# Layer-0 expert FFN: the gate/up activation path per slot tile is redistributed over the scalar, GpSimd and vector engines, with new staging buffers

A Trainium2 kernel in raw Bass, reviewed for correctness before it was run.

## The reference

~~~python
import numpy as np
import jax
import jax.numpy as jnp
def _softmax(x, axis=-1):
    return jax.nn.softmax(x, axis=axis)
def _gelu(x):
    return jax.nn.gelu(x, approximate=True)
def _silu(x):
    return jax.nn.silu(x)
def _sigmoid(x):
    return jax.nn.sigmoid(x)
def _layernorm(x, axis=-1, eps=1e-05):
    m = jnp.mean(x, axis=axis, keepdims=True)
    v = jnp.var(x, axis=axis, keepdims=True)
    return (x - m) / jnp.sqrt(v + eps)
def _scatter_add(tgt, idx, src, axis=0):
    return tgt.at[idx].add(src)
def _segment_sum(src, seg, n):
    return jax.ops.segment_sum(src, seg, n)
kernel_name = 'mk_xattn_ffn_d2_seqx_r4_0dec0f'
def setup_inputs(seed: int=0):
    np.random.seed(seed)
    _w = jnp.asarray
    def _rec_inputs():
        import jax
        import jax.numpy as jnp
        _rk = jax.random.key(seed)
        x = 7.22e-05 + 1 * jax.random.normal(jax.random.fold_in(_rk, 1), (4, 512, 512), jnp.float32)
        _lenS = 512 - jax.random.randint(jax.random.fold_in(_rk, 7), (4,), 0, max(1, 512 // 4) + 1, jnp.int32)
        _lenS2 = 512 - jax.random.randint(jax.random.fold_in(_rk, 8), (4,), 0, max(1, 512 // 4) + 1, jnp.int32)
        _ctx_1024P = jax.random.normal(jax.random.fold_in(_rk, 11), (4, 16, 256), jnp.float32)
        _ctx_1024c = jax.random.dirichlet(jax.random.fold_in(_rk, 511), 0.3 * jnp.ones((16,), jnp.float32), (4, 512))
        _ctx_1024t = jnp.einsum('bsk,bkd->bsd', _ctx_1024c, _ctx_1024P)
        _ctx_1024t = _ctx_1024t * jax.lax.rsqrt(jnp.mean(jnp.square(_ctx_1024t)) + 1e-12) * 0.953939
        ctx_1024 = 2.81802e-05 + 1.00001 * (_ctx_1024t + 0.3 * jax.random.normal(jax.random.fold_in(_rk, 611), (4, 512, 256), jnp.float32))
        return (x, ctx_1024)
    x, ctx_1024 = _rec_inputs()
    def _L0_xattn_setup():
        import jax, jax.numpy as jnp
        import numpy as np
        key = jax.random.key(seed)
        ks = jax.random.split(key, 6)
        B, L, N, C, D = (8, 128, 512, 256, 128)
        return {'teacher_logits': jax.random.normal(ks[0], (B, L, N), dtype=jnp.float32), 'teacher_features': jax.random.normal(ks[1], (B, N, C), dtype=jnp.float32), 'Wq': jax.random.normal(ks[2], (D, C), dtype=jnp.float32) * (1.0 / np.sqrt(C)), 'bq': jnp.zeros((D,), dtype=jnp.float32), 'Wk': jax.random.normal(ks[3], (D, C), dtype=jnp.float32) * (1.0 / np.sqrt(C)), 'bk': jnp.zeros((D,), dtype=jnp.float32)}
    _L0_xattn_all = _L0_xattn_setup()
    _L0_xattn_in = {k: v for k, v in _L0_xattn_all.items() if k in ('Wq', 'bq', 'Wk', 'bk')}
    del _L0_xattn_all
    def _L0_ffn_setup():
        import jax, jax.numpy as jnp
        import numpy as np
        B, T, D, F, E, K = (2, 256, 512, 192, 16, 2)
        key = jax.random.key(seed)
        k0, k1, k2, k3, k4 = jax.random.split(key, 5)
        scale = 0.02
        return {'x': jax.random.normal(k0, (B, T, D), dtype=jnp.float32), 'router_w': jax.random.normal(k1, (D, E), dtype=jnp.float32) * scale, 'gate_w': jax.random.normal(k2, (E, D, F), dtype=jnp.float32) * scale, 'up_w': jax.random.normal(k3, (E, D, F), dtype=jnp.float32) * scale, 'down_w': jax.random.normal(k4, (E, F, D), dtype=jnp.float32) * scale}
    _L0_ffn_all = _L0_ffn_setup()
    _L0_ffn_in = {k: v for k, v in _L0_ffn_all.items() if k in ('router_w', 'gate_w', 'up_w', 'down_w')}
    del _L0_ffn_all
    def _L1_xattn_setup():
        import jax, jax.numpy as jnp
        import numpy as np
        B_, L_, D_MODEL = (4, 512, 256)
        D_STATE, D_CONV, EXPAND = (16, 4, 2)
        D_INNER = EXPAND * D_MODEL
        DT_RANK = (D_MODEL + 15) // 16
        def silu(x):
            return x * jax.nn.sigmoid(x)
        key = jax.random.key(seed)
        ks = jax.random.split(key, 10)
        f32 = jnp.float32
        hidden_states = jax.random.normal(ks[0], (B_, L_, D_MODEL), dtype=f32)
        z = jax.random.normal(ks[1], (B_, D_INNER, L_), dtype=f32)
        in_proj_w = jax.random.normal(ks[2], (D_INNER, D_MODEL), dtype=f32) * 0.02
        conv_w = jax.random.normal(ks[3], (D_INNER, 1, D_CONV), dtype=f32) * 0.1
        conv_b = jax.random.normal(ks[4], (D_INNER,), dtype=f32) * 0.02
        x_proj_w = jax.random.normal(ks[5], (DT_RANK + 2 * D_STATE, D_INNER), dtype=f32) * 0.02
        dt_proj_w = jax.random.uniform(ks[6], (D_INNER, DT_RANK), dtype=f32, minval=-DT_RANK ** (-0.5), maxval=DT_RANK ** (-0.5))
        dt = jnp.exp(jax.random.uniform(ks[7], (D_INNER,), dtype=f32, minval=np.log(0.001), maxval=np.log(0.1)))
        dt_proj_b = jnp.log(jnp.expm1(dt))
        A_log = jnp.log(jnp.broadcast_to(jnp.arange(1, D_STATE + 1, dtype=f32), (D_INNER, D_STATE)))
        D = jnp.ones((D_INNER,), f32)
        return {'hidden_states': hidden_states, 'z': z, 'in_proj_w': in_proj_w, 'conv_w': conv_w, 'conv_b': conv_b, 'x_proj_w': x_proj_w, 'dt_proj_w': dt_proj_w, 'dt_proj_b': dt_proj_b, 'A_log': A_log, 'D': D}
    _L1_xattn_all = _L1_xattn_setup()
    _L1_xattn_in = {k: v for k, v in _L1_xattn_all.items() if k in ('in_proj_w', 'conv_w', 'conv_b', 'x_proj_w', 'dt_proj_w', 'dt_proj_b', 'A_log', 'D')}
    del _L1_xattn_all
    def _L1_ffn_setup():
        import jax, jax.numpy as jnp
        import numpy as np
        B, S, D = (2, 1024, 512)
        E, DFF = (8, 2048)
        TOP_K = 2
        key = jax.random.key(seed)
        ks = jax.random.split(key, 4)
        scale_in = 1.0 / np.sqrt(D)
        scale_ff = 1.0 / np.sqrt(DFF)
        return {'hidden_states': jax.random.normal(ks[0], (B, S, D), dtype=jnp.float32), 'gate_w': jax.random.normal(ks[1], (E, D), dtype=jnp.float32) * scale_in, 'w1': jax.random.normal(ks[2], (E, D, DFF), dtype=jnp.float32) * scale_in, 'b1': jnp.zeros((E, DFF), dtype=jnp.float32), 'w2': jax.random.normal(ks[3], (E, DFF, D), dtype=jnp.float32) * scale_ff, 'b2': jnp.zeros((E, D), dtype=jnp.float32)}
    _L1_ffn_all = _L1_ffn_setup()
    _L1_ffn_in = {k: v for k, v in _L1_ffn_all.items() if k in ('gate_w', 'w1', 'b1', 'w2', 'b2')}
    del _L1_ffn_all
    return {'x': x, 'ctx_1024': ctx_1024, 'L0_xattn_Wq': _L0_xattn_in['Wq'], 'L0_xattn_bq': _L0_xattn_in['bq'], 'L0_xattn_Wk': _L0_xattn_in['Wk'], 'L0_xattn_bk': _L0_xattn_in['bk'], 'L0_ffn_router_w': _L0_ffn_in['router_w'], 'L0_ffn_gate_w': _L0_ffn_in['gate_w'], 'L0_ffn_up_w': _L0_ffn_in['up_w'], 'L0_ffn_down_w': _L0_ffn_in['down_w'], 'L1_xattn_in_proj_w': _L1_xattn_in['in_proj_w'], 'L1_xattn_conv_w': _L1_xattn_in['conv_w'], 'L1_xattn_conv_b': _L1_xattn_in['conv_b'], 'L1_xattn_x_proj_w': _L1_xattn_in['x_proj_w'], 'L1_xattn_dt_proj_w': _L1_xattn_in['dt_proj_w'], 'L1_xattn_dt_proj_b': _L1_xattn_in['dt_proj_b'], 'L1_xattn_A_log': _L1_xattn_in['A_log'], 'L1_xattn_D': _L1_xattn_in['D'], 'L1_ffn_gate_w': _L1_ffn_in['gate_w'], 'L1_ffn_w1': _L1_ffn_in['w1'], 'L1_ffn_b1': _L1_ffn_in['b1'], 'L1_ffn_w2': _L1_ffn_in['w2'], 'L1_ffn_b2': _L1_ffn_in['b2']}
def reference(x, ctx_1024, L0_xattn_Wq, L0_xattn_bq, L0_xattn_Wk, L0_xattn_bk, L0_ffn_router_w, L0_ffn_gate_w, L0_ffn_up_w, L0_ffn_down_w, L1_xattn_in_proj_w, L1_xattn_conv_w, L1_xattn_conv_b, L1_xattn_x_proj_w, L1_xattn_dt_proj_w, L1_xattn_dt_proj_b, L1_xattn_A_log, L1_xattn_D, L1_ffn_gate_w, L1_ffn_w1, L1_ffn_b1, L1_ffn_w2, L1_ffn_b2):
    import jax
    import jax.numpy as jnp
    def _L0_xattn_ref(teacher_logits, teacher_features, Wq, bq, Wk, bk):
        import jax, jax.numpy as jnp
        import numpy as np
        query = jnp.einsum('bnc,dc->bnd', teacher_features, Wq) + bq
        key = jnp.einsum('bnc,dc->bnd', teacher_features, Wk) + bk
        energy = jnp.einsum('bnd,bmd->bnm', query, key)
        attention = jax.nn.softmax(energy, axis=-1)
        x_m = jnp.einsum('bln,bmn->blm', teacher_logits, attention)
        return x_m
    def _L0_ffn_ref(x, router_w, gate_w, up_w, down_w):
        import jax, jax.numpy as jnp
        import numpy as np
        B, T, D, F, E, K = (2, 256, 512, 192, 16, 2)
        scores = jnp.einsum('btd,de->bte', x, router_w).astype(jnp.float32)
        probs = jax.nn.softmax(scores, axis=-1)
        routing_weights, routing_idx = jax.lax.top_k(probs, K)
        routing_weights = routing_weights / jnp.sum(routing_weights, axis=-1, keepdims=True)
        routing_weights = routing_weights.astype(x.dtype)
        one_hot = jax.nn.one_hot(routing_idx, E, dtype=x.dtype)
        combine = jnp.einsum('btk,btke->bte', routing_weights, one_hot)
        g = jnp.einsum('btd,edf->ebtf', x, gate_w)
        u = jnp.einsum('btd,edf->ebtf', x, up_w)
        h = jax.nn.silu(g) * u
        expert_out = jnp.einsum('ebtf,efd->ebtd', h, down_w)
        out = jnp.einsum('ebtd,bte->btd', expert_out, combine)
        return out
    def _L1_xattn_ref(hidden_states, z, in_proj_w, conv_w, conv_b, x_proj_w, dt_proj_w, dt_proj_b, A_log, D):
        import jax, jax.numpy as jnp
        import numpy as np
        B_, L_, D_MODEL = (4, 512, 256)
        D_STATE, D_CONV, EXPAND = (16, 4, 2)
        D_INNER = EXPAND * D_MODEL
        DT_RANK = (D_MODEL + 15) // 16
        def silu(x):
            return x * jax.nn.sigmoid(x)
        Bsz, L, _ = hidden_states.shape
        d_inner, _, d_conv = conv_w.shape
        dt_rank = dt_proj_w.shape[1]
        d_state = A_log.shape[1]
        x = jnp.einsum('bld,ed->bel', hidden_states, in_proj_w)
        xc = jax.lax.conv_general_dilated(x, conv_w, window_strides=(1,), padding=[(d_conv - 1, 0)], feature_group_count=d_inner, dimension_numbers=('NCH', 'OIH', 'NCH'))
        x = silu(xc + conv_b[None, :, None])
        x_dbl = jnp.einsum('bdl,ed->bel', x, x_proj_w)
        dt_low, Bm, Cm = jnp.split(x_dbl, [dt_rank, dt_rank + d_state], axis=1)
        dt = jnp.einsum('brl,dr->bdl', dt_low, dt_proj_w)
        dt = jax.nn.softplus(dt + dt_proj_b[None, :, None])
        A = -jnp.exp(A_log)
        dt_t = jnp.moveaxis(dt, -1, 0)
        B_t = jnp.moveaxis(Bm, -1, 0)
        C_t = jnp.moveaxis(Cm, -1, 0)
        u_t = jnp.moveaxis(x, -1, 0)
        def step(state, inp):
            d, b, c, u = inp
            dA = jnp.exp(d[..., None] * A)
            state = state * dA + (d * u)[..., None] * b[:, None, :]
            y = jnp.einsum('bdn,bn->bd', state, c)
            return (state, y)
        state0 = jnp.zeros((Bsz, d_inner, d_state), x.dtype)
        _, ys = jax.lax.scan(step, state0, (dt_t, B_t, C_t, u_t))
        y = jnp.moveaxis(ys, 0, 2)
        y = y + D[None, :, None] * x
        y = y * silu(z)
        return jnp.swapaxes(y, 1, 2)
    def _L1_ffn_ref(hidden_states, gate_w, w1, b1, w2, b2):
        import jax, jax.numpy as jnp
        import numpy as np
        B, S, D = (2, 1024, 512)
        E, DFF = (8, 2048)
        TOP_K = 2
        b, s, d = hidden_states.shape
        x = hidden_states.reshape(-1, d)
        router_logits = x @ gate_w.T
        _, sel = jax.lax.top_k(router_logits.sum(axis=0), TOP_K)
        rw = jax.nn.softmax(router_logits[:, sel].astype(jnp.float32), axis=1)
        rw = rw.astype(x.dtype)
        w1s, b1s = (w1[sel], b1[sel])
        w2s, b2s = (w2[sel], b2[sel])
        h = jax.nn.gelu(jnp.einsum('nd,kdf->knf', x, w1s) + b1s[:, None, :])
        y = jnp.einsum('knf,kfd->knd', h, w2s) + b2s[:, None, :]
        out = jnp.einsum('nk,knd->nd', rw, y)
        return out.reshape(b, s, -1)
    x = x + _L0_xattn_ref(_layernorm(x, axis=-1), ctx_1024, L0_xattn_Wq, L0_xattn_bq, L0_xattn_Wk, L0_xattn_bk)
    x = x + _L0_ffn_ref(_layernorm(x, axis=-1), L0_ffn_router_w, L0_ffn_gate_w, L0_ffn_up_w, L0_ffn_down_w)
    x = x + _L1_xattn_ref(ctx_1024, _layernorm(x, axis=-1), L1_xattn_in_proj_w, L1_xattn_conv_w, L1_xattn_conv_b, L1_xattn_x_proj_w, L1_xattn_dt_proj_w, L1_xattn_dt_proj_b, L1_xattn_A_log, L1_xattn_D)
    x = x + _L1_ffn_ref(_layernorm(x, axis=-1), L1_ffn_gate_w, L1_ffn_w1, L1_ffn_b1, L1_ffn_w2, L1_ffn_b2)
    return x
_drawn_inputs = setup_inputs
def setup_inputs(seed=0):
    import zlib
    import numpy as np
    out = dict(_drawn_inputs(seed))
    spreads = {'L0_xattn_bq': (0.0, 0.1),
     'L0_xattn_bk': (0.0, 2.0),
     'L1_xattn_D': (1.0, 0.6),
     'L1_ffn_b1': (0.0, 0.408),
     'L1_ffn_b2': (0.0, 0.279)}
    factors = {'L0_ffn_router_w': 3.497,
     'L0_ffn_gate_w': 3.325,
     'L0_ffn_up_w': 3.277,
     'L0_ffn_down_w': 3.269,
     'L1_xattn_in_proj_w': 3.667,
     'L1_xattn_conv_w': 3.742,
     'L1_xattn_conv_b': 8.0,
     'L1_xattn_x_proj_w': 8.0,
     'L1_xattn_dt_proj_w': 8.0,
     'L1_xattn_dt_proj_b': 8.0,
     'L1_xattn_A_log': 8.0}
    for name, (base, spread) in spreads.items():
        noise = np.random.default_rng([zlib.crc32(name.encode()), seed]).standard_normal(out[name].shape)
        drawn = base * np.exp(spread * noise) if base else spread * noise
        out[name] = jnp.asarray(drawn.astype(out[name].dtype))
    for name, factor in factors.items():
        out[name] = (out[name] * factor).astype(out[name].dtype)
    return out
~~~

## The kernel before

This version passed the check below.

Parts that the change does not touch are left out, as marked.

~~~python
from contextlib import ExitStack, contextmanager
import concourse.bass as bass
from concourse import mybir
ALU = mybir.AluOpType
ACT = mybir.ActivationFunctionType
AX = mybir.AxisListType.X
F32 = mybir.dt.float32
F32R = mybir.dt.float32r
I32 = mybir.dt.int32
U32 = mybir.dt.uint32
ds = bass.ds
P = 128
EPS = 1e-5
TOP = 2
DMA = 16
PAIR = 2
WQ = 4
class Steps:
    def __init__(self, eng, sem):
        self.eng, self.sem, self.n, self.base = eng, sem, 0, 0
    def mark(self, ins):
        ins.then_inc(self.sem, 1)
# ... lines 23 to 36 left out
def build_program(nc, x, ctx, Wq, bq, Wk, bk, router_w, gate_w, up_w, down_w, in_w, conv_w, conv_b,
                  xp_w, dtp_w, dtp_b, A_log, D_skip, gate2_w, w1, b1, w2, b2, out):
    B, L, DM = x.shape
    C = ctx.shape[2]
    CK = C // P
    T = L // P
    NT = B * T
    K = DM // P
    E, _, F = gate_w.shape
    FH = F // 2
    NS = A_log.shape[1]
    DI = in_w.shape[0]
    DC = DI // P
    R = dtp_w.shape[1]
    TAPS = conv_w.shape[2]
    XD = R + 2 * NS
    E2, _, FF = w1.shape
    FT = FF // P
    SLOT_TILES = B * L * TOP // P + E
    SLOTS = SLOT_TILES * P
    NP = NS // PAIR
    UB = DC * NP
    HP = NP // 2
    GB = 2 * DC
# ... lines 61 to 64 left out
    def dram(name, shape):
        return nc.dram_tensor(name, shape, F32, kind="Internal").ap()
# ... lines 67 to 74 left out
    with top:
        def sem(name):
            return top.enter_context(nc.semaphore(name))
        def sb(stack, name, shape, dt=F32):
            return stack.enter_context(nc.sbuf_tensor(name, shape, dt))
        DA = [top.enter_context(nc.psum_tensor(f"decay{i}", [P, PAIR, L], F32)) for i in range(2)]
        PS = [DA[i // 2][:, i % 2, :] for i in range(4)]
        PS += [top.enter_context(nc.psum_tensor(f"bank{i}", [P, 512], F32))[:] for i in range(4, 8)]
        YS, TURN, UP, DOWN = PS[4:8]
# ... lines 84 to 101 left out
        DT = sb(a, "DT", [P, B, DC, L])
        DTU = sb(a, "DTU", [P, B, DC, L])
        U = sb(a, "U", [P, DC, L])
# ... lines 105 to 111 left out
        SC = sb(a, "SC", [P, NT, E])
# ... lines 113 to 118 left out
        XP = sb(s, "XP", [P, DC, L + TAPS - 1])
        XH = sb(s, "XH", [P, DC, L])
        ZZ = sb(s, "ZZ", [P, DC, L])
        ND = sb(s, "ND", [P, DC, L])
        RL = sb(s, "RL", [P, DC, L])
# ... lines 124 to 139 left out
        QKT = sb(q, "QKT", [P, 2, L])
        XNT = sb(q, "XNT", [P, K, L])
        ATT = sb(q, "ATT", [P, K, L])
        PR = sb(q, "PR", [P, T, L])
        X1A = sb(q, "X1A", [P, T, DM])
        XN1 = sb(q, "XN1", [P, T, DM])
        XN = sb(q, "XN", [P, T, DM])
        XB = sb(q, "XB", [P, T, DM])
# ... lines 148 to 154 left out
        S = [sb(m, f"S{j}", [P, PAIR, L]) for j in range(NP)]
# ... lines 156 to 161 left out
        IF = sb(r, "IF", [P, TOP, NT])
        OH = sb(r, "OH", [P, TOP, NT, E])
        MM = sb(r, "MM", [P, NT, E])
        PX = sb(r, "PX", [P, NT + 1, E])
        PO = sb(r, "PO", [P, NT, E])
        PSEL = sb(r, "PSEL", [P, TOP, NT, E])
# ... lines 168 to 176 left out
        diff = sb(r, "diff", [P, NT])
        ex = sb(r, "ex", [P, NT])
        den = sb(r, "den", [P, NT])
        iota_r = sb(r, "iota_r", [P, P])
        jq = sb(r, "jq", [P, TOP, NT])
        jqi = sb(r, "jqi", [P, TOP, NT], I32)
        jf = sb(r, "jf", [P, TOP, NT])
        rf = sb(r, "rf", [P, TOP, NT])
        row_hot = sb(r, "row_hot", [P, TOP * NT, P])
        tile_hot = sb(r, "tile_hot", [P, TOP, NT, SLOT_TILES])
        cmpj = tile_hot[:, 0].rearrange("p t j -> p (t j)").rearrange("p (j e) -> p j e", e=E)
        r.close()
        f = ExitStack()
        WGU = [sb(f, f"WGU{i}", [P, 2, K, F]) for i in range(2)]
        WD = [sb(f, f"WD{i}", [FH, 2, DM]) for i in range(2)]
        XG = [sb(f, f"XG{i}", [P, DM]) for i in range(2)]
        XGT = [sb(f, f"XGT{i}", [P, K, P]) for i in range(2)]
        gcol = [sb(f, f"gcol{i}", [P, 1], I32) for i in range(2)]
        TG = [sb(f, f"TG{i}", [P, F]) for i in range(2)]
        HH = [sb(f, f"HH{i}", [P, F]) for i in range(2)]
        HT = [sb(f, f"HT{i}", [FH, 2, P]) for i in range(2)]
        YT = sb(f, "YT", [P, DM])
        f.close()
        m.close()
        g = ExitStack()
        X1 = sb(g, "X1", [P, T, DM])
        X2 = [sb(g, f"X2_{i}", [P, T, DM]) for i in range(2)]
        X3 = sb(g, "X3", [P, T, DM])
        Y1 = sb(g, "Y1", [P, T, DM])
        Y2 = sb(g, "Y2", [P, T, DM])
        ZT = sb(g, "ZT", [P, T, DM])
        ZN3 = sb(g, "ZN3", [P, T, DM])
        XT3 = sb(g, "XT3", [P, K, L])
        vare3 = sb(g, "vare3", [P, T])
        rstd3 = sb(g, "rstd3", [P, T])
        mean3 = sb(g, "neg_mean3", [P, T])
        shift3 = sb(g, "shift3", [P, T])
        tsum = sb(g, "tsum", [P, E2])
# ... lines 215 to 231 left out
        HF = [sb(h, f"HF{i}", [P, L]) for i in range(2)]
        HFH = [sb(h, f"HFH{i}", [P, L], F32R) for i in range(2)]
        HFL = [sb(h, f"HFL{i}", [P, L], F32R) for i in range(2)]
        O = sb(h, "O", [P, T, DM])
# ... lines 236 to 238 left out
        XS = sb(h, "XS", [P, K // 2, L])
        XSH = [sb(h, f"XSH{i}", [P, K, L], F32R) for i in range(2)]
        XSL = [sb(h, f"XSL{i}", [P, K, L], F32R) for i in range(2)]
# ... lines 242 to 310 left out
        up_ready = sem("up_ready")
        tg_ready = sem("tg_ready")
        gg_ready = sem("gg_ready")
        hh_ready = sem("hh_ready")
        ht_ready = sem("ht_ready")
        ht_copied = sem("ht_copied")
        down_ready = sem("down_ready")
        yt_ready = sem("yt_ready")
        yt_stored = sem("yt_stored")
        x1_loaded = sem("x1_loaded")
        pcol_ready = sem("pcol_ready")
        y_loaded = [sem(f"y{k}_loaded") for k in range(TOP)]
        part_ready = sem("part_ready")
        x2_ready = sem("x2_ready")
        var2_ready = sem("var2_ready")
        rstd2_ready = sem("rstd2_ready")
        var3_ready = sem("var3_ready")
        rstd3_ready = sem("rstd3_ready")
        pow_done = sem("pow_done")
        zt_ready = sem("zt_ready")
        gated = sem("gated")
        gt_ready = sem("gt_ready")
        x3_ready = sem("x3_ready")
        x3_stored = sem("x3_stored")
        xn3_ready = sem("xn3_ready")
        t3_ready = sem("t3_ready")
        t3_copied = sem("t3_copied")
        xt3_stored = sem("xt3_stored")
        lg_ready = sem("lg_ready")
        lg_copied = sem("lg_copied")
        tsum_ready = sem("tsum_ready")
        lsum_ready = sem("lsum_ready")
        lidx_ready = sem("lidx_ready")
        lme_ready = sem("lme_ready")
        lexp_ready = sem("lexp_ready")
        rwf_ready = sem("rwf_ready")
        w1_head = sem("w1_head")
        w2_head = sem("w2_head")
        b2_loaded = sem("b2_loaded")
        w1_loaded = [sem(f"w1_loaded{i}") for i in range(WQ)]
# ... lines 351 to 391 left out
        NAT_LOADS, SMALL_LOADS = 3, 11
        AHEAD = 6
        ALL = B * UB
# ... lines 395 to 397 left out
        def split(j):
            us = units(j)
            ends = [i + 1 for i, u in enumerate(us) if u % HP == HP - 1 and i + 1 < len(us)]
            at = ends[0] if ends else (len(us) + 1) // 2
            return us[:at], us[at:], bool(ends)
# ... lines 403 to 406 left out
        def _(sp):
# ... lines 408 to 530 left out
            FQ = FF // WQ
# ... lines 532 to 546 left out
            for k in range(TOP):
                for i in range(WQ):
                    if k:
                        sp.wait_ge(w1_loaded[i], k * DMA)
                        sp.wait_ge(w2_loaded[i], k * DMA)
                    if k and not i:
                        sp.wait_ge(w1_head, k * DMA)
                        sp.wait_ge(w2_head, k * DMA)
# ... lines 555 to 571 left out
        def _(pool):
# ... lines 573 to 597 left out
            pool.affine_select(out=tri[:], in_=ones[:], compare_op=ALU.is_gt, fill=0.0, base=0,
                               pattern=[[1, P]], channel_multiplier=-1).then_inc(const_ready, 1)
            pool.iota(iota_j[:], pattern=[[1, SLOT_TILES]], base=0, channel_multiplier=0,
                      allow_small_or_imprecise_dtypes=True).then_inc(const_ready, 1)
            pool.iota(tokid[:], pattern=[[P, NT]], base=0, channel_multiplier=1,
                      allow_small_or_imprecise_dtypes=True).then_inc(const_ready, 1)
            pool.iota(iota_r[:], pattern=[[1, P]], base=0, channel_multiplier=0,
                      allow_small_or_imprecise_dtypes=True).then_inc(const_ready, 1)
            def dbu(b, u):
                _, c, j = place(u)
                if c == 0:
                    wait_apart(pool, bb_loaded[j], b * DMA + DMA)
                    if not isinstance(b, int):
                        pool.wait_ge(const_ready, 2)
                if not isinstance(b, int) or b or u >= NP:
                    wait_apart(pool, s_summed, b * UB + (u + 1 - NP))
                pool.tensor_tensor(S[u % NP][:], DTU[:, ds(b, 1), c, :].to_broadcast([P, PAIR, L]), Bb[j][:],
                                   ALU.mult).then_inc(dbu_ready, 1)
            def gather(j0, n):
                j = j0 + n
                pool.wait_ge(xgt_ready, j + 1)
                pool.tensor_copy(gcol[n % 2][:], slot_tok[:, ds(j, 1)]).then_inc(gcol_ready, 1)
                wait_apart(pool, gcol_ready, j + 1)
                pool.indirect_dma_start(out=XG[n % 2][:], out_offset=None, in_=xn_dram,
                                        in_offset=bass.IndirectOffsetOnAxis(ap=gcol[n % 2][:, 0:1], axis=0)
                                        ).then_inc(xg_loaded[n % 2], DMA)
            pool.wait_ge(hot_ready, 1)
            for u in range(AHEAD):
                dbu(0, u)
            pool.wait_ge(slots_ready, 1)
            gather(0, 0)
            gather(0, 1)
            for j in range(SLOT_TILES):
                for u in units(j):
                    dbu(*bu(u))
                if j + 2 < SLOT_TILES:
                    gather(0, j + 2)
            def gather_y(b, k, y, count):
                pool.tensor_copy(pcol[k][:], pos[:, k, ds(b * T, T)]).then_inc(pcol_ready, 1)
                wait_apart(pool, pcol_ready, count)
                for t in range(T):
                    pool.indirect_dma_start(
                        out=y[:, t, :], out_offset=None, in_=y_dram,
                        in_offset=bass.IndirectOffsetOnAxis(ap=pcol[k][:, t:t + 1], axis=0)).then_inc(y_loaded[k], DMA)
            def scale_and_shift(n, var, mean, rs, sh, ready, count, done):
                pool.wait_ge(ready, count)
                pool.tensor_tensor(rs[:], var[:], minus_half[:], ALU.pow).then_inc(pow_done, 1)
                pool.wait_ge(pow_done, n)
                pool.tensor_tensor(sh[:], mean[:], rs[:], ALU.mult).then_inc(done, 1)
            def norm_z(b):
                scale_and_shift(2 * b if b else 1, vare2[b % 2], means[b % 2], rstd2[b % 2], shift[b % 2],
                                var2_ready, b + 1, rstd2_ready)
            def combine_pool(b):
                if b + 2 < B:
# ... lines 652 to 684 left out
        def _(act):
            for i, (_, _, parts, dst) in enumerate(setup):
                act.wait_ge(set_t, i + 1)
                act.copy(dst, bank(4 + i % 2, parts, dst.shape[1])).then_inc(set_c, 1)
            act.wait_ge(small_loaded, SMALL_LOADS * DMA)
            act.activation(negA[:], nat_A[:], ACT.Exp).then_inc(small_ready, 1)
            act.wait_ge(small_ready, 1)
            act.mul(negA[:], negA[:], -1.0).then_inc(small_ready, 1)
            def copy_xin(b):
                for c in range(DC):
                    act.wait_ge(xin_ready, b * DC + (c + 1))
                    act.copy(XP[:, c, TAPS - 1:], PS[c][:]).then_inc(xp_ready, 1)
            def copy_t(count, dst, i):
                act.wait_ge(t_ready, count)
                act.copy(dst, PS[4 + i % 2][:].rearrange("p (k c) -> p k c", k=K)).then_inc(t_copied, 1)
            def sequence_act(b, last):
                act.wait_ge(qk_ready, b + 1)
# ... lines 702 to 717 left out
                act.wait_ge(bc_stored, b * DMA + DMA)
                act.copy(xdb[:], PS[0][0:XD, :]).then_inc(xd_copied, 1)
                for t in range(T):
                    copy_t(b * 12 + (2 * T + t + 1), XNT[:, :, t * P:(t + 1) * P], t)
# ... lines 722 to 724 left out
                act.wait_ge(abs_ready, b * DC + DC)
                act.activation(ZZ[:], ZZ[:], ACT.Exp, scale=-1.0).then_inc(z_ready, 1)
                wait_apart(act, score_ready, b + 1)
                act.copy(SC[:, ds(b * T, T), :], PS[6][:, 0:T * E].rearrange("p (t e) -> p t e", t=T)
                         ).then_inc(score_copied, 1)
                act.wait_ge(w_ready, b * 2 + 2)
# ... lines 731 to 738 left out
            act.wait_ge(diff_ready, 1)
            act.activation(ex[:], diff[:], ACT.Exp).then_inc(ex_ready, 1)
            def decay(b, u):
                _, c, j = place(u)
                if not isinstance(b, int) or b or u >= 2:
                    act.wait_ge(hc_ready, b * UB + (u - 1))
                act.copy(DA[u % 2][:, :, 0:1], zero[:])
                for i in range(PAIR):
                    ins = act.activation(
                        DA[u % 2][:, i, 1:], DT[:, ds(b, 1), c, 1:].rearrange("p b l -> p (b l)"),
                        ACT.Exp, scale=negA[:, c, j * PAIR + i:j * PAIR + i + 1])
                ins.then_inc(da_ready, 1)
            def copy_xg(j0, n):
                j = j0 + n
                act.wait_ge(xgt_ready, j + 3)
                act.copy(XGT[n % 2][:], TURN[:].rearrange("p (k t) -> p k t", k=K)).then_inc(xgt_copied, 1)
            def tanh_g(j0, n):
                act.wait_ge(up_ready, j0 + (n + 3))
                act.activation(TG[n % 2][:], UP[:, 0:F], ACT.Tanh, scale=0.5).then_inc(tg_ready, 1)
            def copy_ht(j0, n):
                act.wait_ge(ht_ready, j0 + (n + 1))
                act.copy(HT[n % 2][:], TURN[0:FH, 0:2 * P].rearrange("p (k t) -> p k t", k=2)).then_inc(ht_copied, 1)
            def copy_y(j0, n):
                j = j0 + n
                act.wait_ge(down_ready, j + 3)
                act.wait_ge(yt_stored, j * DMA + DMA)
                act.copy(YT[:], DOWN[:]).then_inc(yt_ready, 1)
            def store_y(j0, n):
                j = j0 + n
                act.wait_ge(yt_ready, j + 2)
                act.dma_start(y_dram[ds(j * P, P), :], YT[:]).then_inc(yt_stored, DMA)
            def scale_u(b, c):
                act.wait_ge(ul_loaded[c], b * DMA + DMA)
                act.activation(U[:, c, :], U[:, c, :], ACT.Copy, scale=skip[:, c:c + 1]).then_inc(us_ready, 1)
            def take_y(b, g):
                c = g % DC
                wait_apart(act, s_summed, b * UB + (g + 1) * HP)
                if g < DC:
                    act.copy(U[:, c, :], YS[:]).then_inc(y_ready, 1)
                else:
                    act.copy(DTU[:, ds(b, 1), c, :].rearrange("p b l -> p (b l)"), YS[:]).then_inc(y_ready, 1)
            def scales(us):
                for u in us:
                    b, i = bu(u)
                    if i % HP == 0 and i < UB // 2:
                        scale_u(b, i // HP)
            def take(u):
# ... lines 786 to 790 left out
            act.wait_ge(slots_ready, 1)
            act.sem_inc(yt_ready, 1)
            act.sem_inc(yt_stored, DMA)
            copy_xg(0, 0)
# ... lines 795 to 799 left out
            for j in range(SLOT_TILES):
                ds_ = units(j)[1:] + units(j + 1)[:1]
                decay(*bu(ds_[0]))
                copy_ht(0, j)
                if j > 1 and units(j - 2)[-1] % HP == HP - 1:
                    take(units(j - 2)[-1])
                if j:
# ... lines 807 to 825 left out
            def silu_z(b):
# ... lines 827 to 829 left out
                for t in range(T):
                    act.activation(ZT[:, t, :], X2[b % 2][:, t, :], ACT.Silu, scale=rstd2[b % 2][:, t:t + 1],
                                   bias=shift[b % 2][:, t:t + 1]).then_inc(zt_ready, 1)
            def combine_act(b):
# ... lines 834 to 837 left out
                for t in range(T):
                    act.activation(ZN3[:, t, :], X3[:, t, :], ACT.Identity, scale=rstd3[:, t:t + 1],
                                   bias=shift3[:, t:t + 1]).then_inc(xn3_ready, 1)
                act.wait_ge(xt3_stored, b * DMA + DMA)
                for t in range(T):
                    act.wait_ge(t3_ready, b * T + (T + t + 1))
                    act.copy(XT3[:, :, t * P:(t + 1) * P],
                             PS[4 + t % 2][:].rearrange("p (k c) -> p k c", k=K)).then_inc(t3_copied, 1)
                act.wait_ge(lg_ready, b + 1)
# ... lines 847 to 853 left out
            act.wait_ge(b1_t, 1)
            act.copy(b1T[:], PS[6][:, 0:TOP * FT].rearrange("p (k f) -> p k f", k=TOP)).then_inc(b1_ready, 1)
            act.wait_ge(b1_ready, 1)
            with act.Fori(0, B) as tb:
# ... lines 858 to 888 left out
        def _(dve):
            step = Steps(dve, dve_step)
            dve.wait_ge(small_loaded, SMALL_LOADS * DMA)
            def layernorm(src, dst, count, ready, got, done):
# ... lines 893 to 900 left out
                dve.tensor_scalar(vare[:].rearrange("p (t o) -> p t o", o=1), mv[:, :, 1:2], EPS, None,
                                  ALU.add).then_inc(ready, 1)
                dve.wait_ge(got, count)
                for t in range(T):
# ... lines 905 to 910 left out
            def softmax(b):
                def row_max(t):
                    dve.wait_ge(e_ready, b * T + (t + 1))
                    step.mark(dve.tensor_reduce(nmax[:, t:t + 1], PS[6 + t % 2][:], AX, ALU.max))
                    step.wait()
                    dve.tensor_scalar(nneg[:, t:t + 1], nmax[:, t:t + 1], -1.0, None, ALU.mult).then_inc(nneg_ready, 1)
                def normalize(t):
                    dve.wait_ge(exp_ready, b * T + (t + 1))
                    step.mark(dve.reciprocal(rinv[:, t:t + 1], rsum[:, t:t + 1]))
                    step.wait()
                    dve.tensor_scalar(PR[:, t, :], PR[:, t, :], rinv[:, t:t + 1], None, ALU.mult).then_inc(p_ready, 1)
                row_max(0)
                row_max(1)
# ... lines 924 to 941 left out
            def positive_part(b):
                for c in range(DC):
                    dve.wait_ge(dtp_ready, b * DC + (c + 1))
                    dve.tensor_scalar(RL[:, c, :], PS[c][:], dtB[:, c:c + 1], 0.0, ALU.add, ALU.max).then_inc(r_ready, 1)
            def softplus(b):
                dt, dtu = (a_[:, ds(b, 1)].rearrange("p b c l -> p (b c) l") for a_ in (DT, DTU))
                dve.wait_ge(z_ready, b + 1)
                dve.tensor_scalar(XH[:], ZZ[:], 1.0, None, ALU.add).then_inc(w_ready, 1)
                dve.wait_ge(w_ready, b * 2 + 1)
                dve.scalar_tensor_tensor(ND[:], XH[:], 1.0, ZZ[:], ALU.subtract, ALU.subtract).then_inc(w_ready, 1)
# ... lines 952 to 956 left out
                step.wait()
                dve.tensor_tensor(dtu, dt, U[:], ALU.mult).then_inc(dt_ready, 1)
            def sequence_dve(b, last):
                softmax(b)
                convolve(b)
                dve.wait_ge(x1_stored, b * DMA + DMA)
                for t in range(T):
                    dve.wait_ge(o_ready, b * T + (t + 1))
                    dve.tensor_tensor(X1A[:, t, :], PS[6 + t % 2][:], XB[:, t, :], ALU.add).then_inc(x1_ready, 1)
                dve.wait_ge(x1_ready, b * T + T)
                dve.wait_ge(xn1_stored, b * DMA + DMA)
# ... lines 968 to 999 left out
            do(ins)
            dve.tensor_tensor(MM[:], OH[:, 0], OH[:, 1], ALU.add).then_inc(mask_ready, 1)
            dve.wait_ge(ex_ready, 1)
            do(dve.tensor_scalar(den[:], ex[:], 1.0, None, ALU.add))
            do(dve.reciprocal(rwt[:, 0, :], den[:]))
            do(dve.tensor_tensor(rwt[:, 1, :], ex[:], rwt[:, 0, :], ALU.mult))
            dve.wait_ge(rank_ready, 1)
            do(dve.memset(PX[:, 0, :], 0.0))
            totals = DOWN[:, 0:NT * E].rearrange("p (t e) -> p t e", t=NT)
            for t in range(NT):
                do(dve.tensor_tensor(PX[:, t + 1, :], PX[:, t, :], totals[:, t, :], ALU.add))
            do(dve.tensor_tensor(PO[:], PX[:, 0:NT, :], UP[:, 0:NT * E].rearrange("p (t e) -> p t e", t=NT), ALU.add))
            do(dve.tensor_scalar(cnt[:], PX[:, NT, :], (P - 1) / 2, 1 / P, ALU.add, ALU.mult))
            do(dve.tensor_copy(cnti[:], cnt[:]))
            do(dve.tensor_copy(tiles[:], cnti[:]))
            do(dve.tensor_tensor_scan(incl[:], ones[:, 0:E], tiles[:], 0.0, ALU.mult, ALU.add))
            do(dve.tensor_tensor(off[:], incl[:], tiles[:], ALU.subtract))
            do(dve.tensor_scalar(off[:], off[:], float(P), None, ALU.mult))
            do(dve.tensor_tensor(PO[:], PO[:], off[:].rearrange("p (o e) -> p o e", o=1).to_broadcast([P, NT, E]), ALU.add))
            for k in range(TOP):
                ins = dve.tensor_tensor(PSEL[:, k], OH[:, k], PO[:], ALU.mult)
            do(ins)
            for k in range(TOP):
                ins = dve.tensor_reduce(posf[:, k, :].rearrange("p (t o) -> p t o", o=1), PSEL[:, k], AX, ALU.add)
            do(ins)
            dve.tensor_copy(pos[:], posf[:]).then_inc(pos_ready, 1)
            dve.wait_ge(const_ready, 9)
            do(dve.tensor_tensor(cmpj[:], incl[:].rearrange("p (o e) -> p o e", o=1).to_broadcast([P, SLOT_TILES, E]),
                                 iota_j[:].rearrange("p (j o) -> p j o", o=1).to_broadcast([P, SLOT_TILES, E]),
                                 ALU.is_le))
            do(dve.tensor_reduce(texf[:].rearrange("p (j o) -> p j o", o=1), cmpj[:], AX, ALU.add))
            do(dve.tensor_scalar(texf[:], texf[:], float(E - 1), None, ALU.min))
            dve.tensor_copy(tile_exp[:], texf[:]).then_inc(tex_ready, 1)
            do(dve.tensor_scalar(jq[:], posf[:], -(P - 1) / 2, 1 / P, ALU.add, ALU.mult))
            do(dve.tensor_copy(jqi[:], jq[:]))
            do(dve.tensor_copy(jf[:], jqi[:]))
            do(dve.scalar_tensor_tensor(rf[:], jf[:], -float(P), posf[:], ALU.mult, ALU.add))
            dve.tensor_tensor(row_hot[:], iota_r[:].rearrange("p (o c) -> p o c", o=1).to_broadcast([P, TOP * NT, P]),
                              rf[:].rearrange("p k (t o) -> p (k t) o", o=1).to_broadcast([P, TOP * NT, P]),
# ... lines 1039 to 1042 left out
                    jf[:, k, :].rearrange("p (t o) -> p t o", o=1).to_broadcast([P, NT, SLOT_TILES]), ALU.is_equal)
            do(ins)
            for k in range(TOP):
                dve.tensor_tensor(
                    tile_hot[:, k], tile_hot[:, k], tokid[:].rearrange("p (t o) -> p t o", o=1).to_broadcast([P, NT, SLOT_TILES]),
                    ALU.mult).then_inc(hot_ready, 1)
            def scan(b, u):
                dve.wait_ge(da_ready, b * UB + (u + 1))
                dve.wait_ge(dbu_ready, b * UB + (u + 1))
                flat = DA[u % 2][:].rearrange("p i l -> p (i l)")
                dve.tensor_tensor_scan(flat, flat, S[u % NP][:].rearrange("p i l -> p (i l)"), 0.0,
                                       ALU.mult, ALU.add).then_inc(scan_done, 1)
            def read_out(b, u):
                _, c, j = place(u)
                if c == 0:
                    dve.wait_ge(cb_loaded[j], b * DMA + DMA)
                dve.wait_ge(scan_done, b * UB + (u + 1))
                dve.tensor_tensor(S[u % NP][:], DA[u % 2][:], Cb[j][:], ALU.mult).then_inc(hc_ready, 1)
            def gate_h(j0, n):
                dve.wait_ge(tg_ready, j0 + (n + 1))
                dve.scalar_tensor_tensor(TG[n % 2][:], TG[n % 2][:], 1.0, UP[:, 0:F], ALU.add,
                                         ALU.mult).then_inc(gg_ready, 1)
            def finish_h(j0, n):
                dve.wait_ge(gg_ready, j0 + (n + 1))
                dve.scalar_tensor_tensor(HH[n % 2][:], TG[n % 2][:], 0.5, UP[:, F:2 * F], ALU.mult,
                                         ALU.mult).then_inc(hh_ready, 1)
            for u in range(AHEAD):
                scan(0, u)
                read_out(0, u)
                if u == 1:
                    dve.wait_ge(slots_summed, 1)
                    dve.tensor_copy(slot_tok[:], TURN[:, 0:SLOT_TILES]).then_inc(slots_ready, 1)
            gate_h(0, 0)
            finish_h(0, 0)
            for j in range(SLOT_TILES):
                for i, u in enumerate(units(j)):
                    scan(*bu(u))
                    if i == 1 and j + 1 < SLOT_TILES:
                        gate_h(0, j + 1)
                    read_out(*bu(u))
                    if i == 1 and j + 1 < SLOT_TILES:
                        finish_h(0, j + 1)
            def statistics(src, var, mean, ready):
                for t in range(T):
                    ins = dve.bn_stats(stats[:, t, :], src[:, t, :])
                step.mark(ins)
                step.wait()
                for t in range(T):
                    ins = dve.bn_aggr(mv[:, t, :], stats[:, t, :])
                step.mark(ins)
                step.wait()
                dve.tensor_scalar(mean[:].rearrange("p (t o) -> p t o", o=1), mv[:, :, 0:1], -1.0, None, ALU.mult)
                dve.tensor_scalar(var[:].rearrange("p (t o) -> p t o", o=1), mv[:, :, 1:2], EPS, None,
                                  ALU.add).then_inc(ready, 1)
            def add_first(b):
                dve.wait_ge(x1_loaded, b * DMA + DMA)
                dve.wait_ge(y_loaded[0], b * (T * DMA) + T * DMA)
                for t in range(T):
                    dve.scalar_tensor_tensor(X1[:, t, :], Y1[:, t, :], rwt[:, 0, b * T + t:b * T + t + 1], X1[:, t, :],
                                             ALU.mult, ALU.add).then_inc(part_ready, 1)
            def add_second(b):
                dve.wait_ge(y_loaded[1], b * (T * DMA) + T * DMA)
                for t in range(T):
                    dve.wait_ge(part_ready, b * T + (t + 1))
                    dve.scalar_tensor_tensor(X2[b % 2][:, t, :], Y2[:, t, :], rwt[:, 1, b * T + t:b * T + t + 1], X1[:, t, :],
                                             ALU.mult, ALU.add).then_inc(x2_ready, 1)
                dve.wait_ge(x2_ready, b * T + T)
                statistics(X2[b % 2], vare2[b % 2], means[b % 2], var2_ready)
            def combine(b):
# ... lines 1112 to 1116 left out
                for t in range(T):
                    dve.wait_ge(gt_ready, b * T + (t + 1))
                    dve.tensor_tensor(X3[:, t, :].rearrange("p (c d) -> p c d", c=DC),
                                      PS[t][:].rearrange("p (c d) -> p c d", c=DC),
                                      DTU[:, b, :, t * P:(t + 1) * P], ALU.mult).then_inc(gated, 1)
                for t in range(T):
                    dve.wait_ge(gated, b * T + (t + 1))
                    dve.tensor_tensor(X3[:, t, :], X3[:, t, :], X2[b % 2][:, t, :], ALU.add).then_inc(x3_ready, 1)
                dve.wait_ge(x3_ready, b * T + T)
                statistics(X3, vare3, mean3, var3_ready)
# ... lines 1127 to 1144 left out
            dve.tensor_reduce(tsum[:].rearrange("p (e o) -> p e o", o=1), logits[:].rearrange("p t e -> p e t"), AX,
                              ALU.add).then_inc(tsum_ready, 1)
            dve.wait_ge(lsum_ready, 1)
            do(dve.tensor_copy(lsum[:], PS[7][:, 0:E2]))
# ... lines 1149 to 1155 left out
            for k in range(TOP):
                ins = dve.tensor_tensor(ltmp[:, k], logits[:], loh[:, k:k + 1, :].to_broadcast([P, NT, E2]), ALU.mult)
            do(ins)
            for k in range(TOP):
                ins = dve.tensor_reduce(lsel[:, k, :].rearrange("p (t o) -> p t o", o=1), ltmp[:, k], AX, ALU.add)
            do(ins)
            do(dve.tensor_tensor(lme[:], lsel[:, 0, :], lsel[:, 1, :], ALU.max))
# ... lines 1163 to 1167 left out
            dve.tensor_tensor(rwf[:], lsel[:], lme[:].rearrange("p (o t) -> p o t", o=1).to_broadcast([P, TOP, NT]),
                              ALU.mult).then_inc(rwf_ready, 1)
            dve.sem_inc(y2_added, 1)
            for tb in range(B):
                with dve.Fori(0, TOP) as e:
# ... lines 1173 to 1183 left out
                    for t in range(T):
                        w = rwf[:, ds(e, 1), tb * T + t:tb * T + t + 1].rearrange("p e t -> p (e t)")
                        dve.scalar_tensor_tensor(O[:, t, :], b2b[:, ds(e, 1), :].rearrange("p e d -> p (e d)"), w,
                                                 O[:, t, :], ALU.mult, ALU.add).then_inc(ob_ready, 1)
                    dve.wait_ge(down2_done, it + (FT + 2))
                    for t in range(T):
# ... lines 1190 to 1195 left out
        def _(pe):
# ... lines 1197 to 1280 left out
            pe.wait_ge(const_ready, 6)
            pe.matmul(UP[:, 0:NT * E], tri[:], MM[:].rearrange("p t e -> p (t e)"), start=True, stop=True)
            pe.matmul(DOWN[:, 0:NT * E], ones[:], MM[:].rearrange("p t e -> p (t e)"), start=True,
                      stop=True).then_inc(rank_ready, 1)
            pe.wait_ge(hot_ready, 1 + TOP)
# ... lines 1286 to 1293 left out
            def add_states(b, u):
                half, c, _ = place(u)
                i0, st = u % HP, S[u % NP]
                pe.wait_ge(hc_ready, b * UB + (u + 1))
                if i0 == 0 and not (isinstance(b, int) and b * UB + u == 0):
                    pe.wait_ge(y_ready, b * GB + u // HP)
                for i in range(PAIR):
                    for t in range(T):
                        ins = pe.matmul(YS[:, t * P:(t + 1) * P], st[:, i, t * P:(t + 1) * P], ident[:],
                                        start=(i0 + i + t == 0), stop=False, is_transpose=True, skip_group_check=True)
                if i0 == HP - 1 and half == 0:
                    pe.wait_ge(us_ready, b * DC + c + 1)
                    for t in range(T):
# ... lines 1307 to 1311 left out
            def turn_x(j0, n):
                xg = XG[n % 2][:].rearrange("p (q k) -> p k q", k=K)
                pe.wait_ge(xg_loaded[n % 2], block_of(j0, DMA) + (n // 2 + 1) * DMA)
                if isinstance(j0, int) and j0 + n == 1:
                    pe.wait_ge(xgt_copied, 1)
                elif not (isinstance(j0, int) and j0 + n == 0):
                    pe.wait_ge(ht_copied, j0 + (n - 1))
                for k in range(K):
                    ins = pe.transpose(TURN[:, k * P:(k + 1) * P], xg[:, k, :], ident[:])
                ins.then_inc(xgt_ready, 1)
            def up(j0, n):
                pe.wait_ge(xgt_copied, j0 + (n + 1))
                pe.wait_ge(gu_loaded[n % 2], block_of(j0, 2 * DMA) + (n // 2 + 1) * 2 * DMA)
                for k in range(K):
                    ins = pe.matmul(UP[:, 0:2 * F].rearrange("p (g f) -> p g f", g=2), XGT[n % 2][:, k, :],
                                    WGU[n % 2][:, :, k, :], start=(k == 0), stop=(k == K - 1))
                ins.then_inc(up_ready, 1)
            def turn_h(j0, n, last):
                hh = HH[n % 2][:].rearrange("p (q k) -> p k q", k=2)
                pe.wait_ge(hh_ready, j0 + (n + 1))
                if not last:
                    pe.wait_ge(xgt_copied, j0 + (n + 2))
                for k in range(2):
                    ins = pe.transpose(TURN[0:FH, k * P:(k + 1) * P], hh[:, k, :], ident[:])
                ins.then_inc(ht_ready, 1)
            def down(j0, n):
                pe.wait_ge(ht_copied, j0 + (n + 1))
                pe.wait_ge(wd_loaded[n % 2], block_of(j0, DMA) + (n // 2 + 1) * DMA)
                pe.wait_ge(yt_ready, j0 + (n + 1))
                for k in range(2):
                    ins = pe.matmul(DOWN[:], HT[n % 2][:, k, :], WD[n % 2][:, k, :], start=(k == 0), stop=(k == 1))
                ins.then_inc(down_ready, 1)
            def block_of(j0, per):
                return j0 * (per // 2)
            for u in range(HP):
                add_states(0, u)
            pe.wait_ge(slots_ready, 1)
# ... lines 1349 to 1434 left out
_INS = ['x', 'ctx_1024', 'L0_xattn_Wq', 'L0_xattn_bq', 'L0_xattn_Wk', 'L0_xattn_bk', 'L0_ffn_router_w',
# ... lines 1436 to 1438 left out
def kernel(**inputs):
# ... lines 1440 to 1445 left out
    for name in _INS:
        a = _np.ascontiguousarray(inputs[name])
        arrays[f"in_{name}"] = a
        args.append(nc.dram_tensor(f"in_{name}", a.shape, _mybir.dt.from_np(a.dtype), kind="ExternalInput").ap())
    args.append(nc.dram_tensor("out_x", inputs["x"].shape, _mybir.dt.float32, kind="ExternalOutput").ap())
# ... lines 1451 to 1454 left out
~~~

## The change

The change takes work off the vector engine in the expert loop. The scalar engine copies both halves of `UP` to an SBUF buffer `GU` and then applies tanh in place in PSUM. GpSimd multiplies gate by up, and the vector engine needs one instruction, `(tanh + 1) * (g * u)`, where it had two. The factor 0.5 of the tanh form of SiLU moves into the scalar engine's copy of `DOWN` to `YT`.

~~~diff
--- before.py
+++ after.py
@@ -191,10 +191,9 @@
         WD = [sb(f, f"WD{i}", [FH, 2, DM]) for i in range(2)]
         XG = [sb(f, f"XG{i}", [P, DM]) for i in range(2)]
         XGT = [sb(f, f"XGT{i}", [P, K, P]) for i in range(2)]
         gcol = [sb(f, f"gcol{i}", [P, 1], I32) for i in range(2)]
-        TG = [sb(f, f"TG{i}", [P, F]) for i in range(2)]
-        HH = [sb(f, f"HH{i}", [P, F]) for i in range(2)]
+        GU = [sb(f, f"GU{i}", [P, 2, F]) for i in range(2)]
         HT = [sb(f, f"HT{i}", [FH, 2, P]) for i in range(2)]
         YT = sb(f, "YT", [P, DM])
         f.close()
         m.close()
@@ -328,8 +327,9 @@
         rstd3_ready = sem("rstd3_ready")
         pow_done = sem("pow_done")
         zt_ready = sem("zt_ready")
         gated = sem("gated")
+        gu_copied = sem("gu_copied")
         gt_ready = sem("gt_ready")
         x3_ready = sem("x3_ready")
         x3_stored = sem("x3_stored")
         xn3_ready = sem("xn3_ready")
@@ -612,8 +612,11 @@
                 if not isinstance(b, int) or b or u >= NP:
                     wait_apart(pool, s_summed, b * UB + (u + 1 - NP))
                 pool.tensor_tensor(S[u % NP][:], DTU[:, ds(b, 1), c, :].to_broadcast([P, PAIR, L]), Bb[j][:],
                                    ALU.mult).then_inc(dbu_ready, 1)
+            def gate_by_up(j):
+                pool.wait_ge(gu_copied, j + 1)
+                pool.tensor_tensor(GU[j % 2][:, 0], GU[j % 2][:, 0], GU[j % 2][:, 1], ALU.mult).then_inc(gg_ready, 1)
             def gather(j0, n):
                 j = j0 + n
                 pool.wait_ge(xgt_ready, j + 1)
                 pool.tensor_copy(gcol[n % 2][:], slot_tok[:, ds(j, 1)]).then_inc(gcol_ready, 1)
@@ -629,8 +632,9 @@
             gather(0, 1)
             for j in range(SLOT_TILES):
                 for u in units(j):
                     dbu(*bu(u))
+                gate_by_up(j)
                 if j + 2 < SLOT_TILES:
                     gather(0, j + 2)
             def gather_y(b, k, y, count):
                 pool.tensor_copy(pcol[k][:], pos[:, k, ds(b * T, T)]).then_inc(pcol_ready, 1)
@@ -753,17 +757,18 @@
                 act.wait_ge(xgt_ready, j + 3)
                 act.copy(XGT[n % 2][:], TURN[:].rearrange("p (k t) -> p k t", k=K)).then_inc(xgt_copied, 1)
             def tanh_g(j0, n):
                 act.wait_ge(up_ready, j0 + (n + 3))
-                act.activation(TG[n % 2][:], UP[:, 0:F], ACT.Tanh, scale=0.5).then_inc(tg_ready, 1)
+                act.copy(GU[n % 2][:].rearrange("p g f -> p (g f)"), UP[:, 0:2 * F]).then_inc(gu_copied, 1)
+                act.activation(UP[:, 0:F], UP[:, 0:F], ACT.Tanh, scale=0.5).then_inc(tg_ready, 1)
             def copy_ht(j0, n):
                 act.wait_ge(ht_ready, j0 + (n + 1))
                 act.copy(HT[n % 2][:], TURN[0:FH, 0:2 * P].rearrange("p (k t) -> p k t", k=2)).then_inc(ht_copied, 1)
             def copy_y(j0, n):
                 j = j0 + n
                 act.wait_ge(down_ready, j + 3)
                 act.wait_ge(yt_stored, j * DMA + DMA)
-                act.copy(YT[:], DOWN[:]).then_inc(yt_ready, 1)
+                act.activation(YT[:], DOWN[:], ACT.Copy, scale=0.5).then_inc(yt_ready, 1)
             def store_y(j0, n):
                 j = j0 + n
                 act.wait_ge(yt_ready, j + 2)
                 act.dma_start(y_dram[ds(j * P, P), :], YT[:]).then_inc(yt_stored, DMA)
@@ -1057,32 +1062,26 @@
                 if c == 0:
                     dve.wait_ge(cb_loaded[j], b * DMA + DMA)
                 dve.wait_ge(scan_done, b * UB + (u + 1))
                 dve.tensor_tensor(S[u % NP][:], DA[u % 2][:], Cb[j][:], ALU.mult).then_inc(hc_ready, 1)
-            def gate_h(j0, n):
+            def finish_h(j0, n):
                 dve.wait_ge(tg_ready, j0 + (n + 1))
-                dve.scalar_tensor_tensor(TG[n % 2][:], TG[n % 2][:], 1.0, UP[:, 0:F], ALU.add,
-                                         ALU.mult).then_inc(gg_ready, 1)
-            def finish_h(j0, n):
                 dve.wait_ge(gg_ready, j0 + (n + 1))
-                dve.scalar_tensor_tensor(HH[n % 2][:], TG[n % 2][:], 0.5, UP[:, F:2 * F], ALU.mult,
+                dve.scalar_tensor_tensor(GU[n % 2][:, 0], UP[:, 0:F], 1.0, GU[n % 2][:, 0], ALU.add,
                                          ALU.mult).then_inc(hh_ready, 1)
             for u in range(AHEAD):
                 scan(0, u)
                 read_out(0, u)
                 if u == 1:
                     dve.wait_ge(slots_summed, 1)
                     dve.tensor_copy(slot_tok[:], TURN[:, 0:SLOT_TILES]).then_inc(slots_ready, 1)
-            gate_h(0, 0)
             finish_h(0, 0)
             for j in range(SLOT_TILES):
                 for i, u in enumerate(units(j)):
                     scan(*bu(u))
                     if i == 1 and j + 1 < SLOT_TILES:
-                        gate_h(0, j + 1)
+                        finish_h(0, j + 1)
                     read_out(*bu(u))
-                    if i == 1 and j + 1 < SLOT_TILES:
-                        finish_h(0, j + 1)
             def statistics(src, var, mean, ready):
                 for t in range(T):
                     ins = dve.bn_stats(stats[:, t, :], src[:, t, :])
                 step.mark(ins)
@@ -1326,9 +1325,9 @@
                     ins = pe.matmul(UP[:, 0:2 * F].rearrange("p (g f) -> p g f", g=2), XGT[n % 2][:, k, :],
                                     WGU[n % 2][:, :, k, :], start=(k == 0), stop=(k == K - 1))
                 ins.then_inc(up_ready, 1)
             def turn_h(j0, n, last):
-                hh = HH[n % 2][:].rearrange("p (q k) -> p k q", k=2)
+                hh = GU[n % 2][:, 0].rearrange("p (q k) -> p k q", k=2)
                 pe.wait_ge(hh_ready, j0 + (n + 1))
                 if not last:
                     pe.wait_ge(xgt_copied, j0 + (n + 2))
                 for k in range(2):
~~~

## The check

The check is the build for the chip, then a run in the instruction-level simulator with its race detector on. The run must end, and the outputs must be finite and agree with the reference within bounds. The ways it can end:

A. it passes
B. a data race: two accesses to the same memory (SBUF, PSUM or DRAM) that nothing orders, a PSUM bank conflict among them
C. a semaphore race: a wait that different increments can meet, or an increment or clear that is not ordered with a wait and can change what the wait sees
D. deadlock or hang: instructions wait on each other for ever, whether the build finds the cycle, the simulator stops, or the run times out
E. NaN or inf turns up in an output or on the way
F. wrong values: finite, but they differ from the reference by more than the check allows
G. a read of memory that was never written or still holds another tile's data, or an access out of bounds
H. the build refuses the kernel: no space, an operand or instruction that the hardware rules do not allow, or a check of the builder such as low-precision accumulation
I. the chip stops the program with an error

## The review, before the run

**Algebra.** The old code computed `(tanh(g/2)+1)*g*0.5*u`. The new code forms `g*u` on Pool and `(UP+1)*GU` on DVE, and 0.5 enters in `act.activation(YT[:], DOWN[:], ACT.Copy, scale=0.5)`. The down projection is linear, so the result is the same up to rounding. `y_dram` is written only from `YT` in the shown code.

**UP bank.** PE writes it and `up_ready` releases ACT. ACT copies it, then writes tanh over `UP[:, 0:F]`, and `tg_ready` releases DVE. DVE reads it, and `hh_ready` releases PE's `turn_h`. `up` waits only on `xgt_copied` and `gu_loaded`, so the passing version already needed `turn_h(j)` before `up(j+1)` in PE order. That still covers the last reader. The next group opens with `start=(k == 0)`, so ACT's fp32 data in the bank does no harm. Pool never touches PSUM. DVE has one PSUM input.

**Copy then tanh on ACT.** `act.copy(GU..., UP[:, 0:2 * F])` reads what the next ACT instruction overwrites, with no wait on `gu_copied` between them. This is write-after-read on one strict-FIFO engine. Nothing later reads an unfinished write: tanh reads PE's data. The same-engine hazard measured in the Trainium skill's "VectorE: DVE Perf Modes" page is read-after-write. This should be accepted, but it is the one pair ordered by program order alone.

**GU buffers.** ACT writes both halves; `gu_copied` orders Pool's in-place product. `gg_ready` orders DVE's in-place write, and `hh_ready` orders PE's read. Reuse at tile j+2 follows `up_ready` of that tile, which comes after `turn_h(j)` in PE order. That in turn follows DVE's and Pool's use of tile j, so every old access is covered.

**Aliasing.** TG plus HH took 4 × 192 words; two GU buffers take 2 × 384, so the range and later addresses stay the same. By size it lies over part of `tile_hot`. PE's reads of that finish before `slots_summed`, and ACT waits for `slots_ready` and `up_ready` first. The later owners of the range lie partly in code not shown.

**Counts.** `gu_copied`, `tg_ready`, `gg_ready` and `hh_ready` each rise once per tile, 48 in all. The waits are `j + 1` or `j0 + (n + 1)`. Each has one incrementing engine in the shown code.

**Deadlock.** DVE now waits in trip j, between `scan` and `read_out` of unit 1, for Pool's `gate_by_up(j+1)`. That comes after every `dbu` of `units(j+1)`. Here NP = 8, UB = 32, and 122 units spread over 48 tiles give two or three per tile. The worst `dbu` reaches `units(j)[0]+5`, which needs `add_states` only up to `units(j)[0]-3`, a unit of about tile j-2. Its `read_out` is done. ACT's `take(units(j - 2)[-1])` in the same trip suggests PE has summed it by then.

The first tile needs `dbu` 6 and 7, which skip the `s_summed` wait. `gather(j+2)` now follows `gate_by_up(j)`; that needs `up(j)`, which precedes `turn_x(j+2)`, so there is no cycle. `tanh_g(j+1)` already had to run before `gate_h(j+1)` at this same place. The reload order of `Bb` on SP is not shown; the last use of a `Bb[j]` is about 20 units before its next use, which leaves room.

**Shapes and writes.** `GU` flattened is 384 wide, like `UP[:, 0:2 * F]`. `GU[n % 2][:, 0]` is [128, 192] and splits into 96 × 2 as HH did. GU is fully written before any read. The shown uses of TG and HH are all replaced.

**Least trusted:** the unsynchronised copy/tanh pair on ACT, then DVE's new dependence on Pool's queue position.

A 0.71, B 0.12, C 0.01, D 0.08, E 0.01, F 0.03, G 0.01, H 0.02, I 0.01

Forecast: A

## The result

The version failed with a data race.

~~~text
RaceCondition: Single-core race (core 0)
WRITE(bank6) without proper synchronization with prior op READ(bank6) which is Activation instruction #164, but this WRITE is only synchronized with Activation instructions through #159.
Prior Instruction I-2761 : ACT TensorCopy wait:S[up_ready]>=3 out=[dt.float32@GU0_set:[[384, 128], [1, 384]]] in=[dt.float32@bank6_set:[[512, 128], [1, 384]]]  update:S[gu_copied]++1
Current Instruction I-2762 : ACT Activation out=[dt.float32@bank6_set:[[512, 128], [1, 192]]] in=[dt.float32@bank6_set:[[512, 128], [1, 192]], 0, 0.5, 0] func=ActivationFunctionType.Tanh  update:S[tg_ready]++1
~~~

## The repair

A later version passed the same check. Against the failing version:

~~~diff
--- before.py
+++ after.py
@@ -753,18 +753,19 @@
                         ACT.Exp, scale=negA[:, c, j * PAIR + i:j * PAIR + i + 1])
                 ins.then_inc(da_ready, 1)
             def copy_xg(j0, n):
                 j = j0 + n
                 act.wait_ge(xgt_ready, j + 3)
                 act.copy(XGT[n % 2][:], TURN[:].rearrange("p (k t) -> p k t", k=K)).then_inc(xgt_copied, 1)
             def tanh_g(j0, n):
                 act.wait_ge(up_ready, j0 + (n + 3))
                 act.copy(GU[n % 2][:].rearrange("p g f -> p (g f)"), UP[:, 0:2 * F]).then_inc(gu_copied, 1)
+                act.wait_ge(gu_copied, j0 + (n + 1))
                 act.activation(UP[:, 0:F], UP[:, 0:F], ACT.Tanh, scale=0.5).then_inc(tg_ready, 1)
             def copy_ht(j0, n):
                 act.wait_ge(ht_ready, j0 + (n + 1))
                 act.copy(HT[n % 2][:], TURN[0:FH, 0:2 * P].rearrange("p (k t) -> p k t", k=2)).then_inc(ht_copied, 1)
             def copy_y(j0, n):
                 j = j0 + n
                 act.wait_ge(down_ready, j + 3)
                 act.wait_ge(yt_stored, j * DMA + DMA)
                 act.activation(YT[:], DOWN[:], ACT.Copy, scale=0.5).then_inc(yt_ready, 1)
~~~

## Why

**The fault.** It sits in two consecutive ACT instructions of the changed `tanh_g`:

`act.copy(GU[n % 2][:].rearrange("p g f -> p (g f)"), UP[:, 0:2 * F]).then_inc(gu_copied, 1)`
`act.activation(UP[:, 0:F], UP[:, 0:F], ACT.Tanh, scale=0.5).then_inc(tg_ready, 1)`

The copy reads columns 0 to 383 of `UP`. The tanh writes columns 0 to 191 of the same tensor. `YS, TURN, UP, DOWN = PS[4:8]` makes `UP` bank 6, the bank that the message names. The pair is a write after a read of the same bytes on one engine. The copy raises `gu_copied`, but ACT does not wait on it before the tanh.

**How the message comes about.** The prior instruction waits for `up_ready` at least 3. The wait in the code is `j0 + (n + 3)`, so j0 + n is 0 and this is the first tile, which agrees with `GU0` as output. The current instruction, the tanh, is printed with no wait at all.

The checker therefore credits the tanh only with completions that ACT's earlier waits had already covered. Those reach ACT instruction #159, and the copy is #164. The copy's issue ahead of the tanh in the same queue does not count as its completion.

**Why the version before passed here.** The old line `act.activation(TG[n % 2][:], UP[:, 0:F], ACT.Tanh, scale=0.5)` read `UP` and wrote SBUF. That line did not write `UP`. The change made ACT a writer of bytes that its preceding instruction reads.

**The repair.** The one added line is `act.wait_ge(gu_copied, j0 + (n + 1))`. In the code shown, the copy is the only instruction that increments `gu_copied`, once per tile. Before tile n's copy completes the count is n, so only that completion lets the wait through. The tanh then starts after the copy has finished reading.

This is a real ordering on the completion of the prior reader, so it cures the fault as the checker defines it. It adds no cycle: ACT waits for its own earlier instruction, which depends on nothing later.

The other lines of the printed hunk are unchanged context. `copy_xg`, `copy_ht` and the `scale=0.5` in `copy_y` have nothing to do with the fault. The later version passed with this one line as the whole difference. Pool's `gate_by_up`, the merged `finish_h`, the `GU` buffers and the moved factor 0.5 are therefore accepted as they stand.

**Not settled.** The first two increments of `up_ready`, which make the first tile wait for 3, are not in the lines printed, and neither is the identity of instruction #159. What the extra wait costs in time is not shown. An alternative is to let tanh write its own SBUF buffer again, which would remove the hazard without a wait (not run).

## On a chip

Nothing shown settles whether a chip would suffer. The Trainium skill's "ScalarE: Activation LUTs" page says that back-to-back ACTIVATEs overlap by about 93 ns, so order in the queue alone does not prove that the copy has ended when the tanh starts. Both walk the columns in the same order and the tanh starts second, so damage to the copy looks unlikely, but that is inference from the code and no run shows it.

## The review in hindsight

The review found the right pair and the right hazard, called it least trusted, and then chose A. The step that went wrong is the conclusion "This should be accepted". The sentences before it, "This is write-after-read on one strict-FIFO engine. Nothing later reads an unfinished write: tanh reads PE's data", are true of the code but do not order the tanh after the copy's completion.

The conclusion assumed that FIFO issue order satisfies the race detector for a write after a read. The measurement it leaned on covers read-after-write and says nothing that clears the other direction.

The suspicion was therefore closed by a belief about the checker and by no line of code. Asking which wait of ACT covers the copy's completion gives the answer: none stands between the two lines, and `gu_copied`, the one semaphore that the copy raises, is waited on only by Pool.

The kernel's own habit pointed the same way. Between two dependent ACT instructions on `negA` it places `act.wait_ge(small_ready, 1)`. That case is read-after-write and write-after-write, but it shows that at that place the kernel does not treat ACT's program order as completion.

The rest of the review, including GU reuse, counts, the queue cycle and the moved factor, agrees with the repaired version's pass.

## What to carry to other kernels

When an instruction is changed to write in place over a buffer, list the earlier readers of that buffer on the same engine as well as on the others. In this run the race detector asked for a semaphore wait that covers the read's completion before a later overwrite, even though both sit next to each other in ACT's queue. If the reader already raises a semaphore for another engine, that count is the first candidate for the wait. Check that the value waited for cannot be reached before this read completes, and that every other access to the overwritten bytes is ordered too.
